# A change to a kernel

A Trainium2 kernel in Tile. Each change is traced through the code before it is run; then its result is given, and at the end why.

## The inputs

From the reference program:

~~~python
kernel_name = 'mk_decoder_postln_d1_seqx_r4_0f63d9'
~~~

The reference program's inputs, by name, type and shape:

~~~text
x: float32 [4, 512, 512]
ctx_1024: float32 [4, 512, 256]
L0_attn_Wq: float32 [512, 512]
L0_attn_Wk: float32 [512, 512]
L0_attn_Wv: float32 [512, 512]
L0_attn_Wo: float32 [512, 512]
L0_attn_rms_w: float32 [512]
L0_xattn_in_proj_w: float32 [512, 256]
L0_xattn_conv_w: float32 [512, 1, 4]
L0_xattn_conv_b: float32 [512]
L0_xattn_x_proj_w: float32 [48, 512]
L0_xattn_dt_proj_w: float32 [512, 16]
L0_xattn_dt_proj_b: float32 [512]
L0_xattn_A_log: float32 [512, 16]
L0_xattn_D: float32 [512]
L0_ffn_router_weight: float32 [64, 512]
L0_ffn_gate_up_proj: float32 [64, 512, 384]
L0_ffn_down_proj: float32 [64, 192, 512]
~~~

## The kernel

This version passes the check below. Parts that the changes do not touch are left out, as marked.

~~~python
from contextlib import ExitStack
import concourse.bass as bass
import concourse.tile as tile
from concourse import mybir
from concourse.bass import IndirectOffsetOnAxis
from concourse._compat import with_exitstack
F32 = mybir.dt.float32
F32R = mybir.dt.float32r
BF16 = mybir.dt.bfloat16
I32 = mybir.dt.int32
AF = mybir.ActivationFunctionType
ALU = mybir.AluOpType
PSUM = bass.MemoryType.PSUM
DRAM = bass.MemoryType.DRAM
B, T, E = 4, 512, 512
H, D = 16, 32
P = 128
NT = T // P
NK = E // P
DM = 256
NS = 16
NE = 64
CAP = 256
NTOK = B * T
FI = 192
ROWS = NTOK + CAP
XW = E + NE
# ... lines 28 to 39 stand in the diff
def kernel_body(ctx: ExitStack, tc: tile.TileContext, i: dict, out: bass.AP):
    nc = tc.nc
    def pool(name, bufs=1, space=None, stack=ctx):
        if space is None:
            return stack.enter_context(tc.tile_pool(name=name, bufs=bufs))
        return stack.enter_context(tc.tile_pool(name=name, bufs=bufs, space=space))
    dram = pool("dram", 1, DRAM)
    cp = pool("const")
    xext = dram.tile([ROWS, XW], F32, name="xext")
    ya = dram.tile([ROWS, E], F32, name="ya")
    slot_ids = dram.tile([NSLOT, 1], I32, name="slot_ids")
    ident = cp.tile([P, P], F32, name="ident")
    nc.sync.dma_start(ident, i["c_ident"])
    ph1 = ExitStack()
# ... lines 54 to 68 stand in the diff
def unordered(tc, writes, x):
    for w in writes[1:]:
        tc.declare_no_dep(x.ins, w.ins, reason="rows differ")
    after(tc, x, writes[0])
# ... lines 73 to 83 stand in the diff
    w1 = pool("w1", 1, stack=st)
    sb = pool("sb1", 1, stack=st)
    ps = pool("ps1", 1, PSUM, stack=st)
    dram = pool("dram1", 1, DRAM, stack=st)
    xdram = dram.tile([B, NS, T], F32, name="xdram")
    def mm(name):
        return ps.tile([P, 512], F32, tag="mm", name=name, bufs=2)
    def ma(name):
        return ps.tile([P, 512], F32, tag="ma", name=name, bufs=1)
    turnn = [0]
    def mp(name, first=False):
        turnn[0] += 1
        if first and turnn[0] % 3:
            return ps.tile([P, 512], F32, tag="st", name=name, bufs=2)
        return ps.tile([P, 512], F32, tag="mp", name=name, bufs=1)
    ctxs = {}
    def load_ctx(b):
        for h in range(2):
            c = sb.tile([P, NT, P], F32, tag="ctx", name="ctx", bufs=CTXB)
            nc.sync.dma_start(c, i["ctx_1024"][b, :, h * P : (h + 1) * P].rearrange("(t p) e -> p t e", p=P))
            ctxs[b, h] = c
    def mf(name):
        return ps.tile([P, 512], F32, tag="mf", name=name, bufs=1)
# ... lines 107 to 110 left out
    def wsplit(name, src):
        hi = w1.tile([P, NK, E], F32R, name=name + "h")
        lo = w1.tile([P, NK, E], F32R, name=name + "l")
        for k in range(0, NK, 2):
            raw = sb.tile([P, NK, SEG], F32, tag="db", name="raw", bufs=RING)
            raw = raw.rearrange("p k l -> p (k l)")[:, 0 : 2 * E].rearrange("p (k e) -> p k e", k=2)
            nc.sync.dma_start(raw, src[:, k : k + 2, :])
            nc.scalar.copy(hi[:, k : k + 2, :], raw)
            nc.gpsimd.tensor_tensor(lo[:, k : k + 2, :], raw, hi[:, k : k + 2, :].bitcast(F32), ALU.subtract)
        return hi, lo
    eps = w1.tile([P, 1], F32, name="eps")
    nc.vector.memset(eps, 1e-5)
    l1pb = w1.tile([P, 1], F32, name="l1pb")
    nc.vector.memset(l1pb, L1P[1])
    l1pt = w1.tile([P, 1], F32, name="l1pt")
    nc.vector.memset(l1pt, 200.0)
    ones1 = w1.tile([P, 1], F32, name="ones1")
    nc.vector.memset(ones1, 1.0)
    winT = w1.tile([P, 2, E], F32, name="winT")
    xpT = w1.tile([P, NK, 48], F32, name="xpT")
    rtT = w1.tile([P, NK, NE], F32, name="rtT")
    dtwS = w1.tile([80, E], F32R, name="dtwS")
    dtS = w1.tile([80, T], F32R, name="dtS")
    nc.gpsimd.memset(dtwS.bitcast(F32), 0.0)
    nc.gpsimd.memset(dtS.bitcast(F32), 0.0)
    def layernorm(dst, src, tmp, ssum, tag):
# ... lines 137 to 161 stand in the diff
        def proj(dst, w):
            n = 0
            for xj, wj in ((xh, w[0]), (xh, w[1]), (xl, w[0])):
# ... lines 165 to 174 stand in the diff
            pr = pq4[:, :, :, 0:8]
            m2 = sb.tile([P, H, 2, 8], F32, tag="m2", name="m2", bufs=1)
            cb = cosT[:, t : t + 1, :].rearrange("p o (j d) -> p o j d", j=2).to_broadcast([P, H, 2, 8])
# ... lines 178 to 206 stand in the diff
            nc.gpsimd.tensor_tensor(k3, k3, kdec.rearrange("p (h o) -> p h o", o=1).to_broadcast([P, H, 32]), ALU.mult)
        qkvs[b, t] = (qT, qTd, kT, kr, v)
        yield
    def attn_b(b, t):
# ... lines 211 to 239 stand in the diff
                kv = sb.tile([P, NK, P], F32, tag="kv", name="kv", bufs=1)
                nc.vector.tensor_tensor(kv, pk3, bdb, ALU.mult)
                kvs[b] = kv
            else:
                nkv = sb.tile([P, E], F32, tag="sm", name="nkv", bufs=2).rearrange("p (g c) -> p g c", g=NK)
# ... lines 245 to 268 stand in the diff
    def prep(b):
        ctxT = sb.tile([P, 2, T], F32, tag="ctxT", name="ctxT", bufs=1)
        if b > 0:
            load_ctx(b)
        for h in range(2):
            c = ctxs.pop((b, h))
# ... lines 275 to 310 stand in the diff
        yield
    halves = {}
    def prep_half(b, h):
        u = us[b]
        cols = slice(h * HL, (h + 1) * HL)
        dt = sb.tile([P, NK, HL], F32, tag="dt", name="dt", bufs=2)
        dtu = sb.tile([P, NK, HL], F32, tag="dtu", name="dtu", bufs=2)
        for k in range(0, NK, 2):
# ... lines 319 to 325 stand in the diff
        for t in (2 * h, 2 * h + 1):
# ... lines 327 to 336 stand in the diff
                halves[b, h] = (dt, dtu, acc)
            yield
    def softplus(dst, src, k):
        ax = sb.tile([P, 2, HL], F32, tag="ax", name="ax", bufs=1)
        e = sb.tile([P, 2, HL], F32, tag="e", name="e", bufs=1)
        pl = sb.tile([P, 2, HL], F32, tag="pl", name="pl", bufs=1)
        mk = sb.tile([P, 2, HL], mybir.dt.uint8, tag="mk", name="mk", bufs=1)
# ... lines 344 to 371 stand in the diff
    dD = wtile("dD", [P, NK], i["L0_xattn_D"].rearrange("(k p) -> p k", p=P), nc.scalar)
    for h in range(2):
        pt = mm("pt_win")
        for k in range(NK):
            nc.tensor.transpose(pt[:, k * P : (k + 1) * P], win[:, k, h * P : (h + 1) * P], ident)
        nc.scalar.copy(winT[:, h, :], pt)
    pt = mm("pt_xp")
    for k in range(NK):
        nc.tensor.transpose(pt[:, k * 48 : (k + 1) * 48], xpw[:, k * P : (k + 1) * P], ident[:48, :48])
    nc.scalar.copy(xpT.rearrange("p k n -> p (k n)"), pt[:, 0 : NK * 48])
    pt = mm("pt_dt")
    for k in range(NK):
        nc.tensor.transpose(pt[0:16, k * P : (k + 1) * P], dtw[:, k, :], ident)
    nc.scalar.copy(dtwS[0:16, :], pt[0:16, :])
    nc.vector.tensor_tensor(dtwS[64:80, :], pt[0:16, :], dtwS[0:16, :].bitcast(F32), ALU.subtract)
# ... lines 387 to 392 stand in the diff
    wk = wsplit("wk", i["L0_attn_Wk"].rearrange("(k p) n -> p k n", p=P))
    wv = wsplit("wv", i["L0_attn_Wv"].rearrange("(k p) n -> p k n", p=P))
    dmT = wtile("dmT", [P, H, P], i["c_dmT"])
    qdec = wtile("qdec", [P, NK, P], i["c_qdec"], nc.scalar)
    kdec = wtile("kdec", [P, H], i["c_kdec"], nc.scalar)
    rck = wtile("rck", [P, NK], i["c_rck"], nc.scalar)
    bdm = wtile("bdm", [P, P], i["c_bd"], nc.scalar)
    wo = wtile("wo", [P, NK, E], i["L0_attn_Wo"].rearrange("(k p) n -> p k n", p=P))
    rw = wtile("rw", [P, NK], i["L0_attn_rms_w"].rearrange("(k p) -> p k", p=P), nc.scalar)
    rt = sb.tile([NE, E], F32, tag="aT", name="rt", bufs=1)
    nc.scalar.dma_start(rt, i["L0_ffn_router_weight"])
    drain(prep(0))
    drain(prep_half(0, 0))
    for k in range(NK):
        nc.vector.tensor_scalar(wo[:, k, :], wo[:, k, :], rw[:, k : k + 1], None, ALU.mult)
    pt = mm("pt_rt")
    for k in range(NK):
        nc.tensor.transpose(pt[:, k * NE : (k + 1) * NE], rt[:, k * P : (k + 1) * P], ident[:NE, :NE])
    nc.scalar.copy(rtT.rearrange("p k n -> p (k n)"), pt[:, 0 : NK * NE])
    tri = w1.tile([P, P], BF16, name="tri")
    nc.gpsimd.dma_start(tri, i["c_tri"])
    onesb = w1.tile([P, P], BF16, name="onesb")
    nc.vector.memset(onesb, 1.0)
    ecol = wtile("ecol", [P, NE], i["c_ecol"])
    tokid = w1.tile([P, B * NT], I32, name="tokid")
    nc.gpsimd.iota(tokid, [[P, B * NT]], base=0, channel_multiplier=1)
    cnt = w1.tile([P, NE], BF16, name="cnt")
    nc.vector.memset(cnt, 0.0)
    ids0 = sb.tile([P, 2 * NE], I32, tag="sz", name="ids0", bufs=2)
    nc.gpsimd.iota(ids0, [[0, NE], [P, 2]], base=NTOK, channel_multiplier=1)
    slot_writes = [nc.sync.dma_start(slot_ids[:].rearrange("(p c) o -> p (c o)", p=P), ids0)]
    zero = sb.tile([P, E], F32, tag="sz", name="zero", bufs=2)
    nc.vector.memset(zero, 0.0)
    for r in range(CAP // P):
        rs = slice(NTOK + r * P, NTOK + (r + 1) * P)
        nc.sync.dma_start(xext[rs, 0:E], zero)
        nc.sync.dma_start(xext[rs, E:XW], zero[:, 0:NE])
        nc.sync.dma_start(ya[rs, :], zero)
    das = []
    for j in range(2):
        da = w1.tile([P, NK, SEG], F32, name=f"da{j}")
        nc.gpsimd.memset(da, 0.0)
# ... lines 435 to 477 stand in the diff
            x2, sz = acc[t - 2 * h], szs[t - 2 * h]
# ... lines 479 to 499 stand in the diff
            return sb.tile([P, NE], dt, tag="r_" + name, name="r_" + name, bufs=1)
        lg = s64("lg")
# ... lines 502 to 524 stand in the diff
        hi = lg
        nc.vector.tensor_scalar(hi, pos, 128.0, 1.0 - 128.0 * 128.0, ALU.is_ge, ALU.mult)
        ok = s64("ok")
        nc.vector.scalar_tensor_tensor(ok, pos, float(CAP), sel, ALU.is_lt, ALU.mult)
        nc.vector.scalar_tensor_tensor(hi, pos, 128.0, hi, ALU.mult, ALU.add)
        nc.vector.tensor_tensor(hi, ecol, hi, ALU.subtract)
        nc.vector.tensor_tensor(hi, hi, ok, ALU.mult)
        v8 = sb.tile([P, 8], F32, tag="v8", name="v8", bufs=1)
        nc.vector.max(v8, hi)
        rows = sb.tile([P, 8], I32, tag="rows", name="rows", bufs=3)
# ... lines 535 to 559 stand in the diff
            if b > 0:
                yield from prep(b)
                yield from prep_half(b, 0)
            yield from prep_half(b, 1)
    at = attn_all()
# ... lines 565 to 590 stand in the diff
    ps = pool("ps2", 1, PSUM, stack=st)
    ids = sb.tile([P, 2 * NE], I32, name="ids")
    ld = nc.sync.dma_start(ids, slot_ids[:].rearrange("(p c) o -> p (c o)", p=P))
    for w in slot_writes:
        after(tc, ld, w)
    gup = i["L0_ffn_gate_up_proj"]
    dwn = i["L0_ffn_down_proj"]
    NC2 = CAP // P
    raw, wts, rows, xts, pss, hs, outs, adds = {}, {}, {}, {}, {}, {}, {}, {}
    def load(e):
        wg = sb.tile([P, NK, 2 * FI], F32, tag="wg", name="wg", bufs=3)
        nc.sync.dma_start(wg, gup[e].rearrange("(k p) f -> p k f", p=P))
        wd = sb.tile([P, 2, E], F32, tag="wd", name="wd", bufs=3)
        nc.sync.dma_start(wd[:, 0, :], dwn[e, 0:P, :])
        nc.sync.dma_start(wd[0:64, 1, :], dwn[e, P:FI, :])
        raw[e] = (wg, wd)
    def gather(e, c):
        x = sb.tile([P, XW], F32, tag="xg", name="xg", bufs=8)
        nc.gpsimd.indirect_dma_start(
            out=x[:], out_offset=None, in_=xext[:],
            in_offset=IndirectOffsetOnAxis(ap=ids[:, 2 * e + c : 2 * e + c + 1], axis=0))
        rows[e, c] = x
    def wsplit(e, part):
# ... lines 614 to 622 left out
        if part in (0, 1):
            ks = slice(2 * part, 2 * part + 2)
            src = wgv[:, ks, :, 0:P]
            nc.scalar.copy(gh[:, ks, 0:2, :], src)
            nc.vector.tensor_tensor(gl[:, ks, 0:2, :], src, gh[:, ks, 0:2, :].bitcast(F32), ALU.subtract)
        elif part == 2:
            src = wgv[:, :, :, P:FI]
            h_ = gh[:, :, 2, :].rearrange("p k (j f) -> p k j f", j=2)
            nc.scalar.copy(h_, src)
            nc.vector.tensor_tensor(gl[:, :, 2, :].rearrange("p k (j f) -> p k j f", j=2), src, h_.bitcast(F32), ALU.subtract)
        elif part == 3:
            nc.scalar.copy(dh[:, 0, :], wd[:, 0, :])
            nc.vector.tensor_tensor(dl[:, 0, :], wd[:, 0, :], dh[:, 0, :].bitcast(F32), ALU.subtract)
        else:
            nc.scalar.copy(dh[0:64, 1, :], wd[0:64, 1, :])
            nc.vector.tensor_copy(dh[64:128, 1, :], wd[0:64, 1, :])
            nc.vector.tensor_tensor(dl[0:64, 1, :], wd[0:64, 1, :], dh[0:64, 1, :].bitcast(F32), ALU.subtract)
    def turn(e):
        pt = []
        for k in range(NK):
            if k % 2 == 0:
                pt.append(ps.tile([P, 2, CAP], F32, tag="pt", name="pt", bufs=2))
            for c in range(NC2):
                nc.tensor.transpose(pt[-1][:, k % 2, c * P : (c + 1) * P], rows[e, c][:, k * P : (k + 1) * P], ident)
        xts[e] = pt
    def xsplit(e):
        pt = xts[e]
        xh = sb.tile([P, NK, CAP], F32R, tag="xh", name="xh", bufs=2)
        xl = sb.tile([P, NK, CAP], F32R, tag="xl", name="xl", bufs=2)
        for k in range(0, NK, 2):
            nc.scalar.copy(xh[:, k : k + 2, :], pt[k // 2])
            nc.vector.tensor_tensor(xl[:, k : k + 2, :], pt[k // 2], xh[:, k : k + 2, :].bitcast(F32), ALU.subtract)
        xts[e] = (xh, xl)
    def up(e, j):
        gh, gl = wts[e][0:2]
        xh, xl = xts[e]
        if j == 0:
            pg = ps.tile([P, 2, CAP], F32, tag="pg", name="pg", bufs=2)
            pm = ps.tile([P, 512], F32, tag="pm", name="pm", bufs=2)
            pss[e] = (pg, pm)
        pg, pm = pss[e]
        dst = (pg[:, 0, :], pg[:, 1, :], pm[:, 0:CAP])[j]
        n = 0
        for wj, xj in ((gh, xh), (gl, xh), (gh, xl)):
            for k in range(NK):
                nc.tensor.matmul(dst, wj[:, k, j, :], xj[:, k, :], start=(n == 0), stop=(n == 3 * NK - 1))
                n += 1
    def act0(e):
        pg, pm = pss[e]
# ... lines 672 to 674 left out
        nc.vector.tensor_tensor(h0, pg[:, 1, :], s0, ALU.mult)
        hs[e] = [h0]
    def act1(e):
        pg, pm = pss[e]
# ... lines 679 to 681 left out
        nc.vector.tensor_tensor(h1[0:64, :], pm[64:128, 0:CAP], s1[64:128, :], ALU.mult)
        hs[e].append(h1)
    def hsplit0(e):
        h0 = hs[e][0]
        h0h = sb.tile([P, CAP], F32R, tag="h0h", name="h0h", bufs=2)
        h0l = sb.tile([P, CAP], F32R, tag="h0l", name="h0l", bufs=2)
        nc.scalar.copy(h0h, h0)
        nc.vector.tensor_tensor(h0l, h0, h0h.bitcast(F32), ALU.subtract)
        hs[e] = [h0h, h0l]
    def hsplit1(e):
        h1 = hs[e].pop()
        h1s = sb.tile([P, CAP], F32R, tag="h1s", name="h1s", bufs=2)
        nc.scalar.copy(h1s[0:64, :], h1[0:64, :])
        nc.vector.tensor_tensor(h1s[64:128, :], h1[0:64, :], h1s[0:64, :].bitcast(F32), ALU.subtract)
        hs[e].append(h1s)
    def down(e, c):
        dh, dl = wts[e][2:4]
        h0h, h0l, h1s = hs[e]
        cs = slice(c * P, (c + 1) * P)
        po = ps.tile([P, E], F32, tag="po", name="po", bufs=2)
# ... lines 702 to 707 left out
    def scatter(e, c):
        yo = sb.tile([P, E], F32, tag="yo", name="yo", bufs=6)
        nc.scalar.activation(yo, outs.pop((e, c)), AF.Copy, scale=rows.pop((e, c))[:, E + e : E + e + 1])
        w = nc.gpsimd.indirect_dma_start(
            out=ya[:], out_offset=IndirectOffsetOnAxis(ap=ids[:, 2 * e + c : 2 * e + c + 1], axis=0),
            in_=yo[:], in_offset=None, compute_op=ALU.add, bounds_check=ROWS - 1, oob_is_err=True)
        adds[e, c] = w
        if e > 0:
            if c == 1:
                tc.declare_no_dep(w.ins, adds[e, 0].ins, reason="rows differ")
            for cc in range(NC2):
                after(tc, w, adds[e - 1, cc])
    steps = ((load, 4), (gather, 3, 0), (gather, 3, 1), (up, 0, 0), (wsplit, 1, 0), (up, 0, 1), (act0, 0), (wsplit, 1, 1),
             (turn, 1), (hsplit0, 0), (xsplit, 1), (up, 0, 2), (wsplit, 1, 2), (act1, 0), (down, -1, 0), (wsplit, 1, 3), (hsplit1, 0),
             (scatter, -1, 0), (down, -1, 1), (wsplit, 1, 4), (scatter, -1, 1))
    with tc.manual_schedule():
        for j in range(-4, NE + 1):
            for f, d, *args in steps:
                if 0 <= j + d < NE:
                    f(j + d, *args)
    eps = sb.tile([P, 1], F32, name="eps2")
    nc.vector.memset(eps, 1e-5)
    tc.keep_in_program_order(nc.scalar.preload_act_table_set("natural_log_exp_and_others"))
    G = 4
    yv = ya[0:NTOK, :].rearrange("(g c p) d -> g p c d", p=P, c=G)
    ov = out.rearrange("b t d -> (b t) d").rearrange("(g c p) d -> g p c d", p=P, c=G)
    fin = []
    for g in range(NTOK // (G * P)):
        a = sb.tile([P, G, E], F32, tag="fa", name="fa", bufs=4)
        ld = (nc.sync, nc.scalar)[g % 2].dma_start(a, yv[g])
        for c in range(NC2):
            after(tc, ld, adds[NE - 1, c])
        fin.append(a)
    for g, a in enumerate(fin):
        mv = sb.tile([P, G, 2], F32, tag="mv", name="mv", bufs=2)
        for c in range(G):
            st6 = sb.tile([P, 6], F32, tag="st6", name="st6", bufs=4)
# ... lines 745 to 751 stand in the diff
        for c in range(G):
            if c % 2:
                nc.vector.tensor_scalar(o[:, c, :], a[:, c, :], mv[:, c, 0:1], r[:, c : c + 1], ALU.subtract, ALU.mult)
            else:
                nc.scalar.activation(o[:, c, :], a[:, c, :], AF.Identity, bias=nb[:, c : c + 1], scale=r[:, c : c + 1])
        (nc.sync, nc.scalar)[g % 2].dma_start(ov[g], o)
_INS = ["x", "ctx_1024", "L0_attn_Wq", "L0_attn_Wk", "L0_attn_Wv", "L0_attn_Wo", "L0_attn_rms_w",
        "L0_xattn_in_proj_w", "L0_xattn_conv_w", "L0_xattn_conv_b", "L0_xattn_x_proj_w", "L0_xattn_dt_proj_w",
        "L0_xattn_dt_proj_b", "L0_xattn_A_log", "L0_xattn_D", "L0_ffn_router_weight", "L0_ffn_gate_up_proj",
        "L0_ffn_down_proj"]
_OUTS = [((4, 512, 512), "float32")]
def _consts():
    import numpy as np
    f = np.float32
    freq = (f(1.0 / 1024.0) ** np.linspace(0.0, 1.0, 8, dtype=f)).astype(f)
    theta = np.arange(T, dtype=f)[:, None] * freq[None, :]
    cos = np.cos(theta.astype(f)).astype(f)
    sin = np.sin(theta.astype(f)).astype(f)
    ct = np.concatenate([cos, cos], 1).reshape(NT, P, 16).transpose(1, 0, 2)
    sn = np.concatenate([-sin, sin], 1).reshape(NT, P, 16).transpose(1, 0, 2)
    start = 2.0 ** (-2.0 ** (-(4 - 3)))
    slopes = np.array([start * start**k for k in range(H)], dtype=f)
    r = np.exp(-slopes).astype(f).astype(np.float64)
    c = np.arange(P)
# ... lines 776 to 778 left out
    dmT = np.where(diff[None] >= 0, r[:, None, None] ** np.maximum(diff, 0)[None], 0.0).astype(f)
    bd = (c[:, None] // 32 == c[None, :] // 32).astype(f)
    rC = (r ** 128.0).astype(f)
    rck = np.stack([np.repeat(rC[4 * g : 4 * g + 4], 32) for g in range(NK)], 1).astype(f)
    q4 = np.stack([np.repeat(qdec[4 * g : 4 * g + 4], 32, axis=0) for g in range(NK)], 1)
    return {
        "c_ident": np.eye(P, dtype=f),
        "c_cos": ct, "c_sin": sn,
        "c_qdec": q4, "c_kdec": kdec.T, "c_rck": rck, "c_bd": bd,
        "c_dmT": dmT.reshape(NK, 4, P, P).transpose(1, 0, 2, 3).reshape(H, P, P).transpose(1, 0, 2),
        "c_tri": (c[:, None] < c[None, :]).astype(f),
        "c_ecol": np.broadcast_to((BIG - 2.0 * np.arange(NE)).astype(f)[None, :], (P, NE)),
    }
def _build(nc, inputs):
    import numpy as np
    arrays, aps = {}, {}
    consts = _consts()
    for name in _INS + list(consts):
        a = np.ascontiguousarray(consts[name] if name in consts else inputs[name])
        arrays[f"in_{name}_dram"] = a
        aps[name] = nc.dram_tensor(f"in_{name}_dram", a.shape, mybir.dt.from_np(a.dtype), kind="ExternalInput").ap()
    outs = [nc.dram_tensor(f"out_{j}_dram", s, mybir.dt.from_np(np.dtype(d)), kind="ExternalOutput").ap()
# ... lines 801 to 804 left out
def kernel(**inputs):
    import concourse.bacc as bacc
    from concourse.bass_utils import run_bass_kernel_spmd
# ... lines 808 to 811 left out
~~~

## The check

Each version is built for the chip and then run in the instruction-level simulator with its race detector on. The run must end, and the outputs must be finite and agree with the reference within bounds. A version can fail by a data race, a semaphore race, a deadlock, NaN or inf, wrong values, a read of memory that it has not written, or a refusal by the build. The simulator fills memory that was never written with NaN and refuses most reads of bytes that still belong to an earlier tile. Tile gives a tile its slot at its first write; tiles of one tag take their slots in the order in which the code first writes them, while other ready work may be reordered; a deadlock over slots is found when the kernel is built. The race detector takes semaphore waits and drains, with what follows from them, as order. Queue order serves between TensorE's matmuls and transposes, except in the row-tile case below; on another engine it does not order a compute instruction's write after an earlier compute instruction's read, whatever the distance. It also counts as data races, when nothing orders them, two engines on one PSUM bank and 32-partition quadrant, reads included; two matmuls from different row tiles of one tiling mode into one bank and quadrant; and two Pool instructions in which different Q7 cores both read or both write the same 16 partitions, the cores being counted from each operand's start partition. A wait on an engine's compute instruction covers its earlier compute instructions. Most reads of SBUF or PSUM bytes last written under another tensor's name are refused, padding included.

## Change 1, to the kernel above

~~~diff
--- before.py
+++ after.py
@@ -28,12 +28,14 @@
 NSLOT = NE * CAP
 BIG = 32768.0
 L1P = (0.5709343914455971, -0.437830540460525, 0.8083043568124023)
-LEAD = 6
-YA = (24,) + (12,) * 7
-YP = (7, 7)
-RATE_F = 0.4
-F0 = 0
-RING = 3
+LEAD = 36
+YA = (46,) + (36,) * 7
+YP = (25, 25)
+HOPA, HOPB = 18, 15
+SLOTS = 2 * B * NS
+RATE_F = (2.6, 3.4)
+FS = (2, 5)
+RING = 4
 CTXB = 1
 SCAT = 1
 @with_exitstack
@@ -54,15 +56,20 @@
     slot_writes = mixer_body(tc, nc, i, pool, ph1, cp, ident, xext, ya, slot_ids)
     ph1.close()
     ffn_body(tc, nc, i, pool, ctx, cp, ident, xext, ya, slot_ids, out, slot_writes)
-def rsqrt_into(nc, pl, dst, var, eps, tag, n=1.0):
+def rsqrt_steps(nc, pl, dst, var, eps, tag, n=1.0):
     w = dst.shape[-1]
     v = pl.tile([P, 2, w], F32, tag=tag + "v", name=tag + "v", bufs=2)
     y, q = v[:, 0, :], v[:, 1, :]
     nc.scalar.activation(y, var, AF.Ln, bias=eps, scale=1.0 / n)
     nc.scalar.activation(y, y, AF.Exp, scale=-0.5)
+    yield
     nc.vector.scalar_tensor_tensor(q, var, n * 1e-5, y, ALU.add, ALU.mult)
     nc.vector.scalar_tensor_tensor(q, q, -0.5 / n, y, ALU.mult, ALU.mult)
     nc.vector.scalar_tensor_tensor(dst, q, 1.5, y, ALU.add, ALU.mult)
+def drain(g, n=10**9):
+    for _ in range(n):
+        if next(g, "end") == "end":
+            return
 def after(tc, a, b, sync=True):
     kind = mybir.DependencyClass.Sync if sync else mybir.DependencyClass.NoSync
     tc.add_manual_dep(a.ins, b.ins.name, mybir.DependencyInfo(kind, mybir.DependencyReason.DATA), reason="order")
@@ -73,11 +80,8 @@
     writes.append(x)
 def silu(tc, nc, *args):
     xs = [nc.scalar.activation(dst, src, AF.Silu) for dst, src in args]
-    with tc.high_priority():
-        y = nc.scalar.preload_act_table_set("natural_log_exp_and_others")
-    for x in xs:
-        after(tc, y, x, sync=False)
-    return y
+    y = nc.scalar.preload_act_table_set("natural_log_exp_and_others")
+    return xs, y
 HL = T // 2
 SEG = HL + 1
 def mixer_body(tc, nc, i, pool, st, cp, ident, xext, ya, slot_ids):
@@ -137,25 +141,27 @@
         ssq = sb.tile([P, 1], F32, tag=tag + "q", name="ssq", bufs=2)
         nc.scalar.activation(tmp, src, AF.Square, bias=ssum, scale=-float(E), accum_out=ssq)
         rs = sb.tile([P, 2], F32, tag=tag + "r", name="lnr", bufs=2)
-        rsqrt_into(nc, sb, rs[:, 0:1], ssq, eps, tag, float(E) ** 3)
+        yield from rsqrt_steps(nc, sb, rs[:, 0:1], ssq, eps, tag, float(E) ** 3)
         nc.vector.tensor_scalar(rs[:, 1:2], ssum, -1.0 / E, rs[:, 0:1], ALU.mult, ALU.mult)
+        yield
         nc.scalar.activation(dst, src, AF.Identity, bias=rs[:, 1:2], scale=rs[:, 0:1])
     def load_x(b, t):
-        xt = sb.tile([P, E], F32, tag="xt", name="xt", bufs=2)
+        xt = sb.tile([P, E], F32, tag="xt", name="xt", bufs=3)
         nc.sync.dma_start(xt, i["x"][b, t * P : (t + 1) * P, :])
         xts[b, t] = xt
     x1s = {}
+    nextx = {}
     kvs = {}
     qkvs = {}
     def attn_a(b, t):
-        if (b, t) not in xts:
-            load_x(b, t)
         xt = xts[b, t]
         pt = ma("pt_x")
         for k in range(NK):
             nc.tensor.transpose(pt[:, k * P : (k + 1) * P], xt[:, k * P : (k + 1) * P], ident)
+        yield
         xh = sb.tile([P, E], F32R, tag="xh", name="xh", bufs=1)
         nc.scalar.copy(xh, pt)
+        yield
         xl = sb.tile([P, E], F32R, tag="xl", name="xl", bufs=1)
         nc.vector.tensor_tensor(xl, pt, xh.bitcast(F32), ALU.subtract)
         yield
@@ -165,10 +171,13 @@
                 for k in range(NK):
                     nc.tensor.matmul(dst, xj[:, k * P : (k + 1) * P], wj[:, k, :], start=(n == 0), stop=(n == 3 * NK - 1))
                     n += 1
+                    if n == 6:
+                        yield
+            yield
         rot = []
         for name, w in (("q", wq), ("k", wk)):
             pq = ma("p" + name)
-            proj(pq, w)
+            yield from proj(pq, w)
             r = sb.tile([P, H, 2, 16], F32, tag=name + "r", name=name + "r", bufs=1 + (name == "k"))
             pq4 = pq.rearrange("p (h j d) -> p h j d", h=H, j=2)
             nc.scalar.copy(r[:, :, :, 8:16], pq4[:, :, :, 8:16])
@@ -178,29 +187,31 @@
             sn = sinT[:, t : t + 1, :].rearrange("p o (j d) -> p o j d", j=2).to_broadcast([P, H, 2, 8])
             nc.vector.tensor_tensor(r[:, :, :, 0:8], pr, cb, ALU.mult)
             nc.vector.tensor_tensor(m2, pr, sn, ALU.mult)
+            yield
             nc.gpsimd.tensor_tensor(r[:, :, :, 0:8], r[:, :, :, 0:8], m2[:, :, ::-1, :], ALU.add)
             rot.append(r.rearrange("p h j d -> p (h j d)"))
-            yield
         pv = ma("pv")
-        proj(pv, wv)
-        v = sb.tile([P, E], F32, tag="v", name="v", bufs=2)
+        yield from proj(pv, wv)
+        v = sb.tile([P, E], F32, tag="v", name="v", bufs=1)
         nc.scalar.copy(v, pv)
         yield
         qr, kr = rot
         pt = ma("pt_q")
         for k in range(NK):
             nc.tensor.transpose(pt[:, k * P : (k + 1) * P], qr[:, k * P : (k + 1) * P], ident)
-        qT = sb.tile([P, E], F32, tag="qT", name="qT", bufs=2)
+        yield
+        qT = sb.tile([P, E], F32, tag="qT", name="qT", bufs=1)
         nc.scalar.copy(qT, pt)
         qTd = None
         if t > 0:
-            qTd = sb.tile([P, E], F32, tag="qTd", name="qTd", bufs=2)
+            qTd = sb.tile([P, E], F32, tag="qTd", name="qTd", bufs=1)
             nc.vector.tensor_tensor(qTd, pt, qdec.rearrange("p g c -> p (g c)"), ALU.mult)
         yield
         pt = ma("pt_k")
         for k in range(NK):
             nc.tensor.transpose(pt[:, k * P : (k + 1) * P], kr[:, k * P : (k + 1) * P], ident)
-        kT = sb.tile([P, E], F32, tag="kT", name="kT", bufs=2)
+        yield
+        kT = sb.tile([P, E], F32, tag="kT", name="kT", bufs=1)
         nc.scalar.copy(kT, pt)
         if t < NT - 1:
             k3 = kr.rearrange("p (h d) -> p h d", h=H)
@@ -211,29 +222,49 @@
         kv = kvs.get(b)
         qT, qTd, kT, kd, v = qkvs.pop((b, t))
         pa = ps.tile([P, 512], F32, tag="pa", name="pa", bufs=1)
-        if t > 0:
-            for g in range(NK):
-                gs = slice(g * P, (g + 1) * P)
-                nc.tensor.matmul(pa[:, gs], kv[:, g, :], qTd[:, gs], start=(g == 0), stop=False, skip_group_check=True)
-        for hh in range(4):
+        def scores(hh):
             hs = slice(hh * 32, hh * 32 + 32)
             sc = mm("sc")
             for g in range(NK):
                 gs = slice(g * P, (g + 1) * P)
                 nc.tensor.matmul(sc[:, gs], kT[hs, gs], qT[hs, gs], start=True, stop=True, tile_position=(hh * 32, 0))
+            return sc
+        def decay(hh, sc):
             sm = sb.tile([P, 512], F32, tag="sm", name="sm", bufs=2)
             nc.vector.tensor_tensor(sm, sc, dmT[:, 4 * hh : 4 * hh + 4, :].rearrange("p h c -> p (h c)"), ALU.mult)
+            return sm
+        def intra(hh, sm):
+            hs = slice(hh * 32, hh * 32 + 32)
             for g in range(NK):
                 gs = slice(g * P, (g + 1) * P)
                 h = 4 * g + hh
                 nc.tensor.matmul(pa[hs, gs], v[:, h * 32 : h * 32 + 32], sm[:, gs],
                                  start=(t == 0 and g == 0), stop=True, skip_group_check=True, tile_position=(0, hh * 32))
-            yield
+        scs, sms = {}, {}
+        for hh in range(6):
+            if hh == 0 and t > 0:
+                for g in range(NK):
+                    gs = slice(g * P, (g + 1) * P)
+                    nc.tensor.matmul(pa[:, gs], kv[:, g, :], qTd[:, gs], start=(g == 0), stop=False, skip_group_check=True)
+            if hh >= 2:
+                intra(hh - 2, sms.pop(hh - 2))
+            if 1 <= hh <= 4:
+                sms[hh - 1] = decay(hh - 1, scs.pop(hh - 1))
+            if hh < 4:
+                scs[hh] = scores(hh)
+            if hh < 5:
+                yield
         if t < NT - 1:
             pk = mm("pk")
             for g in range(NK):
                 gs = slice(g * P, (g + 1) * P)
                 nc.tensor.matmul(pk[:, gs], kd[:, gs], v[:, gs], start=True, stop=True)
+        yield
+        sq = sb.tile([P, E], F32, tag="sm", name="sq", bufs=2)
+        nc.scalar.activation(sq, pa, AF.Square)
+        aT = sb.tile([P, E], F32, tag="aT", name="aT", bufs=1)
+        nc.scalar.copy(aT, pa)
+        if t < NT - 1:
             bdb = bdm.rearrange("p (o c) -> p o c", o=1).to_broadcast([P, NK, P])
             pk3 = pk.rearrange("p (g c) -> p g c", g=NK)
             if t == 0:
@@ -245,24 +276,29 @@
                 nc.vector.tensor_tensor(nkv, pk3, bdb, ALU.mult)
                 nc.gpsimd.tensor_tensor(kv, kv, rck.rearrange("p (g o) -> p g o", o=1).to_broadcast([P, NK, P]), ALU.mult)
                 nc.gpsimd.tensor_tensor(kv, kv, nkv, ALU.add)
-        sq = sb.tile([P, E], F32, tag="sm", name="sq", bufs=2)
-        nc.scalar.activation(sq, pa, AF.Square)
-        aT = sb.tile([P, E], F32, tag="aT", name="aT", bufs=1)
-        nc.scalar.copy(aT, pa)
+        yield
         pss = mm("pss")
         for g in range(NK):
             nc.tensor.matmul(pss[:, 0:1], sq[:, g * P : (g + 1) * P], ones1, start=(g == 0), stop=(g == NK - 1))
+        yield
         rstd = sb.tile([P, 1], F32, tag="rstd", name="rstd", bufs=2)
-        rsqrt_into(nc, sb, rstd, pss[:, 0:1], eps, "rs", float(E))
-        yield
+        rg = rsqrt_steps(nc, sb, rstd, pss[:, 0:1], eps, "rs", float(E))
+        drain(rg, 1)
         po = mm("po")
         for k in range(NK):
             nc.tensor.matmul(po, aT[:, k * P : (k + 1) * P], wo[:, k, :], start=(k == 0), stop=(k == NK - 1))
+            if k == 1:
+                yield
+        drain(rg)
+        yield
         xr = xts.pop((b, t))
+        if (b, t) in nextx:
+            load_x(*nextx[b, t])
         xsum = sb.tile([P, 1], F32, tag="xsum", name="xsum", bufs=2)
         nc.vector.scalar_tensor_tensor(xr, po, rstd, xr, ALU.mult, ALU.add, accum_out=xsum)
+        yield
         x1 = sb.tile([P, E], F32, tag="x1", name="x1", bufs=6)
-        layernorm(x1, xr, x1, xsum, "a")
+        yield from layernorm(x1, xr, x1, xsum, "a")
         x1s[b, t] = x1
         yield
     us, cTs = {}, {}
@@ -275,36 +311,45 @@
             pt = mp("pt_c", b == 0)
             for t in range(NT):
                 nc.tensor.transpose(pt[:, t * P : (t + 1) * P], c[:, t, :], ident)
+            yield
             nc.scalar.copy(ctxT[:, h, :], pt)
-        yield
+            yield
         u = sb.tile([P, NK, T], F32, tag="u", name="u", bufs=1)
         for k in range(NK):
             px = mp("px", b == 0)
             for h in range(2):
                 nc.tensor.matmul(px, winT[:, h, k * P : (k + 1) * P], ctxT[:, h, :], start=(h == 0), stop=(h == 1))
+            yield
             cv = u[:, k, :]
             nc.scalar.activation(cv, px, AF.Identity, bias=convb[:, k : k + 1], scale=convw[:, k, 3:4])
+            yield
             for s in range(1, 4):
                 nc.vector.scalar_tensor_tensor(cv[:, s:], px[:, : T - s], convw[:, k, 3 - s : 4 - s], cv[:, s:], ALU.mult, ALU.add)
             yield
         if b == 0:
-            y = silu(tc, nc, *((u[:, k, :], u[:, k, :]) for k in range(NK)))
+            xs, y = silu(tc, nc, *((u[:, k, :], u[:, k, :]) for k in range(NK)))
+            for x in xs:
+                after(tc, y, x, sync=False)
             after(tc, nc.scalar.activation(aA, aA, AF.Exp), y, sync=False)
             nc.vector.tensor_scalar(aA, aA, -1.0, None, ALU.mult)
         else:
             silu(tc, nc, (u.rearrange("p k l -> p (k l)"), u.rearrange("p k l -> p (k l)")))
+        yield
         pxd = mp("pxd", b == 0)
         for k in range(NK):
             nc.tensor.matmul(pxd[0:48, :], xpT[:, k, :], u[:, k, :], start=(k == 0), stop=(k == NK - 1))
+        yield
         xd = sb.tile([P, NT, P], F32, tag="ctx", name="xd", bufs=CTXB)[0:48].rearrange("p t e -> p (t e)")
         nc.scalar.copy(xd, pxd[0:48, :])
         nc.scalar.copy(dtS[0:16, :], xd[0:16, :])
         nc.scalar.copy(dtS[64:80, :], xd[0:16, :])
         nc.vector.tensor_tensor(dtS[32:48, :], xd[0:16, :], dtS[0:16, :].bitcast(F32), ALU.subtract)
         nc.sync.dma_start(xdram[b], xd[16:32, :])
+        yield
         pct = mp("pct", b == 0)
         for t in range(NT):
             nc.tensor.transpose(pct[:, t * 16 : (t + 1) * 16], xd[32:48, t * P : (t + 1) * P], ident[32:48, 32:48])
+        yield
         cT = sb.tile([P, NT, NS], F32, tag="cT", name="cT", bufs=2)
         nc.scalar.copy(cT.rearrange("p t n -> p (t n)"), pct[:, 0 : NT * NS])
         us[b], cTs[b] = u, cT
@@ -319,7 +364,8 @@
             pd = mp("pd", (b, h) == (0, 0))
             for kk in (k, k + 1):
                 nc.tensor.matmul(pd[:, (kk - k) * HL : (kk - k + 1) * HL], dtwS[:, kk * P : (kk + 1) * P], dtS[:, cols], start=True, stop=True)
-            softplus(dt[:, k : k + 2, :], pd.rearrange("p (k l) -> p k l", k=2), k)
+            yield
+            yield from softplus(dt[:, k : k + 2, :], pd.rearrange("p (k l) -> p k l", k=2), k)
             nc.vector.tensor_tensor(dtu[:, k : k + 2, :], dt[:, k : k + 2, :], u[:, k : k + 2, cols], ALU.mult)
             yield
         acc = []
@@ -327,10 +373,12 @@
             ud = sb.tile([P, 2, HL], F32, tag="e", name="ud", bufs=1).rearrange("p k l -> p (k l)").rearrange("p (k l) -> p k l", k=NK)
             for k in range(NK):
                 nc.scalar.mul(ud[:, k, :], u[:, k, t * P : (t + 1) * P], dD[:, k : k + 1])
+            yield
             pu = mp("pu")
             for k in range(NK):
                 nc.tensor.transpose(pu[:, k * P : (k + 1) * P], ud[:, k, :], ident)
-            a = sb.tile([P, E], F32, tag="acc", name="acc", bufs=5)
+            yield
+            a = sb.tile([P, E], F32, tag="acc", name="acc", bufs=6)
             nc.scalar.copy(a, pu)
             acc.append(a)
             if t % 2:
@@ -344,28 +392,23 @@
         for j in range(2):
             nc.scalar.activation(dst[:, j, :], src[:, j, :], AF.Relu, bias=dtb[:, k + j : k + j + 1])
             nc.scalar.activation(ax[:, j, :], src[:, j, :], AF.Abs, bias=dtb[:, k + j : k + j + 1])
+        yield
         nc.scalar.activation(e, ax, AF.Exp, scale=-1.0)
         nc.scalar.activation(ax, e, AF.Ln, bias=1.0)
         nc.scalar.activation(pl, e, AF.Square, scale=L1P[0], bias=l1pb)
         nc.scalar.activation(mk, e, AF.Relu, scale=-1e4, bias=l1pt)
+        yield
         nc.vector.scalar_tensor_tensor(pl, pl, L1P[2], e, ALU.add, ALU.mult)
         nc.vector.copy_predicated(ax, mk, pl)
         nc.vector.tensor_tensor(dst, ax, dst, ALU.add)
-    def drain(g, n=10**9):
-        for _ in range(n):
-            if next(g, "end") == "end":
-                return
-    def chain(*gs):
-        for g in gs:
-            yield from g
     load_ctx(0)
     win = sb.tile([P, NK, DM], F32, tag="u", name="win", bufs=1)
     nc.scalar.dma_start(win, i["L0_xattn_in_proj_w"].rearrange("(k p) n -> p k n", p=P))
     convw = wtile("convw", [P, NK, 4], i["L0_xattn_conv_w"].rearrange("(k p) o w -> p k (o w)", p=P), nc.scalar)
     convb = wtile("convb", [P, NK], i["L0_xattn_conv_b"].rearrange("(k p) -> p k", p=P))
-    xpw = sb.tile([48, E], F32, tag="qT", name="xpw", bufs=2)
+    xpw = sb.tile([48, E], F32, tag="qT", name="xpw", bufs=1)
     nc.scalar.dma_start(xpw, i["L0_xattn_x_proj_w"])
-    dtw = sb.tile([P, NK, 16], F32, tag="kT", name="dtw", bufs=2)
+    dtw = sb.tile([P, NK, 16], F32, tag="kT", name="dtw", bufs=1)
     nc.sync.dma_start(dtw, i["L0_xattn_dt_proj_w"].rearrange("(k p) n -> p k n", p=P))
     dtb = wtile("dtb", [P, NK], i["L0_xattn_dt_proj_b"].rearrange("(k p) -> p k", p=P), nc.scalar)
     aA = wtile("aA", [P, NK, NS], i["L0_xattn_A_log"].rearrange("(k p) n -> p k n", p=P))
@@ -387,6 +430,7 @@
     nc.scalar.copy(dtwS[32:48, :], pt[0:16, :])
     xts = {}
     load_x(0, 0)
+    load_x(0, 1)
     wq = wsplit("wq", i["L0_attn_Wq"].rearrange("(k p) n -> p k n", p=P))
     cosT = wtile("cosT", [P, NT, 16], i["c_cos"], nc.scalar)
     sinT = wtile("sinT", [P, NT, 16], i["c_sin"], nc.scalar)
@@ -435,43 +479,66 @@
         das.append(da)
     carry = w1.tile([P, NS, NK], F32, name="carry")
     bbs = {}
-    def scan_step(b, h, n):
-        dt, dtu, acc = halves[b, h]
-        cT = cTs[b]
-        if n % 2 == 0:
+    dbs = {}
+    def scan_bb(m):
+        s, n = divmod(m, NS)
+        b, h = divmod(s, 2)
+        if n % 2 == 0 and m < SLOTS:
             bb = sb.tile([P, 2, HL], F32, tag="bb", name="bb", bufs=2)
             nc.sync.dma_start(bb, xdram[b, n : n + 2, h * HL : (h + 1) * HL].rearrange("(o n) l -> o n l", o=1).to_broadcast([P, 2, HL]))
-            bbs[0] = bb
-        da = das[n % 2]
-        for k in range(NK):
-            nc.scalar.activation(da[:, k, 1:SEG], dt[:, k, :], AF.Exp, scale=aA[:, k, n : n + 1])
+            bbs[m // 2] = bb
+    def scan_mul(m):
+        s, n = divmod(m, NS)
+        b, h = divmod(s, 2)
+        dt, dtu, _ = halves[b, h]
         db = sb.tile([P, NK, SEG], F32, tag="db", name="db", bufs=RING)
+        dbs[m] = db
         if h == 0:
             nc.gpsimd.memset(db[:, :, 0], 0.0)
         else:
-            nc.scalar.copy(db[:, :, 0], carry[:, n, :])
-        mul = nc.gpsimd.tensor_tensor(db[:, :, 1:SEG], dtu, bbs[0][:, n % 2 : n % 2 + 1, :].to_broadcast([P, NK, HL]), ALU.mult)
-        s = db
-        nc.vector.tensor_tensor_scan(s.rearrange("p k l -> p (k l)"), da.rearrange("p k l -> p (k l)"),
-                                     db.rearrange("p k l -> p (k l)"), 0.0, ALU.mult, ALU.add)
-        if h == 0:
-            nc.scalar.copy(carry[:, n, :], s[:, :, HL])
-        for j in range(2):
-            pst = ps.tile([P, 512], F32, tag="st", name="pst", bufs=2)
-            for k in range(NK):
-                nc.tensor.transpose(pst[:, k * P : (k + 1) * P], s[:, k, 1 + j * P : 1 + (j + 1) * P], ident)
-            nc.vector.scalar_tensor_tensor(acc[j], pst, cT[:, 2 * h + j, n : n + 1], acc[j], ALU.mult, ALU.add)
-        return mul
+            nc.gpsimd.tensor_copy(db[:, :, 0], carry[:, n, :])
+        nc.gpsimd.tensor_tensor(db[:, :, 1:SEG], dtu, bbs[m // 2][:, n % 2 : n % 2 + 1, :].to_broadcast([P, NK, HL]), ALU.mult)
+    def scan_exp(m, ks):
+        s, n = divmod(m, NS)
+        dt = halves[divmod(s, 2)][0]
+        for k in ks:
+            nc.scalar.activation(das[n % 2][:, k, 1:SEG], dt[:, k, :], AF.Exp, scale=aA[:, k, n : n + 1])
+    def scan_run(m):
+        n, h = m % NS, m // NS % 2
+        db = dbs[m]
+        flat = db.rearrange("p k l -> p (k l)")
+        nc.vector.tensor_tensor_scan(flat, das[n % 2].rearrange("p k l -> p (k l)"), flat, 0.0, ALU.mult, ALU.add)
+    psts = {}
+    def scan_turn(m, j):
+        s = dbs[m]
+        if j == 0 and m // NS % 2 == 0:
+            nc.gpsimd.tensor_copy(carry[:, m % NS, :], s[:, :, HL])
+        pst = ps.tile([P, 512], F32, tag="st", name="pst", bufs=2)
+        for k in range(NK):
+            nc.tensor.transpose(pst[:, k * P : (k + 1) * P], s[:, k, 1 + j * P : 1 + (j + 1) * P], ident)
+        psts[m, j] = pst
+        if j == 1:
+            del dbs[m]
+    def scan_sum(m, j):
+        s, n = divmod(m, NS)
+        b, h = divmod(s, 2)
+        acc = halves[b, h][2]
+        nc.vector.scalar_tensor_tensor(acc[j], psts.pop((m, j)), cTs[b][:, 2 * h + j, n : n + 1], acc[j], ALU.mult, ALU.add)
     def finish(b, h):
         acc = halves[b, h][2]
         szs, pzs = [], []
         for t in (2 * h, 2 * h + 1):
-            pz = mp("pz") if t % 2 else mf("pz")
+            pz = mf("pz")
             for k in range(NK):
                 nc.tensor.transpose(pz[:, k * P : (k + 1) * P], x1s[b, k][:, t * P : (t + 1) * P], ident)
             sz = sb.tile([P, E], F32, tag="sz", name="sz", bufs=2)
             szs.append(sz)
+            yield
+            if t % 2 == 0:
+                nc.scalar.copy(sz, pz)
+                pz = sz
             pzs.append(pz)
+            yield
         silu(tc, nc, *zip(szs, pzs))
         yield
         for t in (2 * h, 2 * h + 1):
@@ -479,21 +546,25 @@
             nc.vector.tensor_tensor(x2, x2, sz, ALU.mult)
             xsum = sb.tile([P, 1], F32, tag="xsum2", name="xsum2", bufs=2)
             nc.vector.scalar_tensor_tensor(x2, x2, 1.0, x1s[b, t], ALU.mult, ALU.add, accum_out=xsum)
-            layernorm(x2, x2, sz, xsum, "b")
-            yield
+            yield
+            yield from layernorm(x2, x2, sz, xsum, "b")
+            yield
+            r0 = b * T + t * P
+            nc.sync.dma_start(xext[r0 : r0 + P, 0:E], x2)
+            nc.sync.dma_start(ya[r0 : r0 + P, :], x2)
             pt = mf("pt_2")
             for k in range(NK):
                 nc.tensor.transpose(pt[:, k * P : (k + 1) * P], x2[:, k * P : (k + 1) * P], ident)
+            yield
             nc.scalar.copy(sz, pt)
+            yield
             plg = mf("plg")
             for k in range(NK):
                 nc.tensor.matmul(plg[:, 0:NE], sz[:, k * P : (k + 1) * P], rtT[:, k, :], start=(k == 0), stop=(k == NK - 1))
+            yield
             wt = sb.tile([P, NE], F32, tag="wt", name="wt", bufs=2)
-            route(b, t, plg, wt)
-            r0 = b * T + t * P
-            nc.sync.dma_start(xext[r0 : r0 + P, 0:E], x2)
+            yield from route(b, t, plg, wt)
             nc.sync.dma_start(xext[r0 : r0 + P, E:XW], wt)
-            nc.sync.dma_start(ya[r0 : r0 + P, :], x2)
             yield
     def route(b, t, plg, wt):
         def s64(name, dt=F32):
@@ -502,23 +573,26 @@
         nc.vector.tensor_copy(lg, plg[:, 0:NE])
         m8 = sb.tile([P, 8], F32, tag="m8", name="m8", bufs=1)
         nc.vector.max(m8, lg)
+        nm = sb.tile([P, 1], F32, tag="nm", name="nm", bufs=1)
+        nc.vector.tensor_scalar(nm, m8[:, 0:1], -1.0, None, ALU.mult)
         rp = s64("rp")
         nc.vector.match_replace(rp, m8, lg, -3.0e38)
         sel = s64("sel", BF16)
         nc.vector.tensor_tensor(sel, lg, rp, ALU.not_equal)
-        nm = sb.tile([P, 1], F32, tag="nm", name="nm", bufs=1)
-        nc.vector.tensor_scalar(nm, m8[:, 0:1], -1.0, None, ALU.mult)
+        yield
         ex = s64("ex")
         se = sb.tile([P, 2], F32, tag="se", name="se", bufs=1)
         nc.scalar.activation(ex, lg, AF.Exp, bias=nm, accum_out=se[:, 0:1])
+        pp = plg[:, NE : 2 * NE]
+        nc.tensor.matmul(pp, tri, sel, start=True, stop=False)
+        nc.tensor.matmul(pp, onesb, cnt, start=False, stop=True)
+        yield
         rs = sb.tile([P, 2], F32, tag="rsm", name="rsm", bufs=1)
         nc.vector.reciprocal(rs[:, 0:1], se[:, 0:1])
         nc.vector.scalar_tensor_tensor(ex, ex, rs[:, 0:1], sel, ALU.mult, ALU.mult, accum_out=se[:, 1:2])
         nc.vector.reciprocal(rs[:, 1:2], se[:, 1:2])
         nc.vector.tensor_scalar(wt, ex, rs[:, 1:2], None, ALU.mult)
-        pp = plg[:, NE : 2 * NE]
-        nc.tensor.matmul(pp, tri, sel, start=True, stop=False)
-        nc.tensor.matmul(pp, onesb, cnt, start=False, stop=True)
+        yield
         nc.vector.tensor_tensor(cnt, cnt, sel, ALU.add)
         pos = rp
         nc.vector.tensor_copy(pos, pp)
@@ -535,25 +609,28 @@
         nc.vector.tensor_scalar(rows, v8, -1.0, BIG, ALU.mult, ALU.add)
         scats.extend((rows, b * NT + t, k) for k in range(8))
     scats = []
-    def scatter(n, behind=None):
+    def scatter(n):
         for rows, j, k in scats[:n]:
             w = nc.gpsimd.indirect_dma_start(
                 out=slot_ids[:], out_offset=IndirectOffsetOnAxis(ap=rows[:, k : k + 1], axis=0),
                 in_=tokid[:, j : j + 1], in_offset=None, bounds_check=NSLOT - 1, oob_is_err=False)
             unordered(tc, slot_writes, w)
-            if behind is not None:
-                after(tc, w, behind, sync=False)
         del scats[:n]
+    tiles = [(b, t) for b in range(B) for t in range(NT)]
+    nextx.update(zip(tiles, tiles[2:]))
     def attn_all():
-        tiles = [(b, t) for b in range(B) for t in range(NT)]
         yield from attn_a(*tiles[0])
         for j, bt in enumerate(tiles):
             gb = attn_b(*bt)
             ga = attn_a(*tiles[j + 1]) if j + 1 < len(tiles) else iter(())
-            for _ in range(6):
-                drain(gb, 1)
+            nb = 0
+            for n in range(HOPA):
                 drain(ga, 1)
+                while nb < (n + 1) * HOPB / HOPA:
+                    drain(gb, 1)
+                    nb += 1
                 yield
+            drain(ga)
             drain(gb)
     def prep_all():
         for b in range(B):
@@ -565,26 +642,57 @@
     pr = prep_all()
     fin = iter(())
     drain(at, LEAD)
-    for s in range(2 * B):
-        b, h = divmod(s, 2)
-        if s > 0:
-            fin = finish(*divmod(s - 1, 2))
-        na, nf, np = 0, 0, 0
-        for n in range(NS):
-            scatter(SCAT, scan_step(b, h, n))
-            while na < YA[s] * (n + 1) / NS:
-                drain(at, 1)
-                na += 1
-            while nf < RATE_F * (n + 1 - F0):
-                drain(fin, 1)
-                nf += 1
-            while np < YP[h] * (n + 1) / NS:
-                drain(pr, 1)
-                np += 1
+    cn = [0, 0]
+    with tc.manual_schedule():
+        scan_bb(0)
+        scan_mul(0)
+        scan_exp(0, range(NK))
+        for m in range(SLOTS + 1):
+            s, n = divmod(m, NS)
+            h = s % 2
+            nf = 0
+            if n == FS[h] and 0 < s:
+                drain(fin)
+                fin = finish(*divmod(s - 1, 2))
+                nfin = 0
+            def others(frac):
+                if m == SLOTS:
+                    return
+                x = (n + frac) / NS
+                while cn[0] < sum(YA[:s]) + YA[s] * x:
+                    drain(at, 1)
+                    cn[0] += 1
+                while cn[1] < sum(YP[i % 2] for i in range(s)) + YP[h] * x:
+                    drain(pr, 1)
+                    cn[1] += 1
+            if m % 2 == 0:
+                scan_bb(m + 2)
+            if m < SLOTS:
+                scan_run(m)
+            if m > 0:
+                scan_turn(m - 1, 0)
+                scan_turn(m - 1, 1)
+            if m + 1 < SLOTS:
+                scan_mul(m + 1)
+                scatter(SCAT)
+                scan_exp(m + 1, (0, 1))
+            others(0.33)
+            if m > 0:
+                scan_sum(m - 1, 0)
+            others(0.5)
+            if m > 0:
+                scan_sum(m - 1, 1)
+            if s > 0 and n >= FS[h]:
+                while nfin < RATE_F[h] * (n - FS[h] + 1):
+                    drain(fin, 1)
+                    nfin += 1
+            if m + 1 < SLOTS:
+                scan_exp(m + 1, (2, 3))
+            others(1.0)
+        drain(at)
         drain(fin)
-    drain(at)
-    drain(finish(B - 1, 1))
-    scatter(len(scats))
+        drain(finish(B - 1, 1))
+        scatter(len(scats))
     return slot_writes
 def ffn_body(tc, nc, i, pool, st, cp, ident, xext, ya, slot_ids, out, slot_writes):
     sb = pool("sb2", 1, stack=st)
@@ -745,7 +853,7 @@
             nc.vector.bn_stats(st6, a[:, c, :])
             nc.vector.bn_aggr(mv[:, c, :], st6)
         r = sb.tile([P, G], F32, tag="lnr", name="lnr", bufs=2)
-        rsqrt_into(nc, sb, r, mv[:, :, 1], eps, "ln")
+        drain(rsqrt_steps(nc, sb, r, mv[:, :, 1], eps, "ln"))
         nb = sb.tile([P, G], F32, tag="lnb", name="lnb", bufs=2)
         nc.vector.scalar_tensor_tensor(nb, mv[:, :, 0], -1.0, r, ALU.mult, ALU.mult)
         o = sb.tile([P, G, E], F32, tag="fo", name="fo", bufs=2)
~~~

### Trace

1. The hunks, in diff order.
   - Constants: LEAD 36, YA sums to 298, YP 25, FS (2, 5), RATE_F (2.6, 3.4), RING 4.
   - `rsqrt_steps` and `drain` replace `rsqrt_into`. `silu` loses its order edges for b > 0.
   - `layernorm` yields. `xt` has 3 slots and `nextx` is new.
   - `attn_a`, `attn_b`: more yields, a score/decay/intra skew; `v`, `qT`, `qTd`, `kT` drop to 1 slot.
   - `prep`, `prep_half`, `softplus`: yields; `acc` has 6 slots.
   - The scan splits into `scan_bb/mul/exp/run/turn/sum`; the carry moves to Pool.
   - `finish`, `route`: yields, `pz` on `mf` only, DMAs moved.
   - The main loop runs under `tc.manual_schedule()`; the last rsqrt is drained.

2. Space. `db` gains one slot of 4*257*4 = 4112 bytes per partition; `xt` and `acc` gain 2048 each, 8208 in all. `v`, `qT`, `qTd`, `kT` give back 4 * 2048 = 8192. Net growth is 16 bytes, 32 with padding. PSUM tags stay mm 2, ma 1, st 2, mp 1, mf 1, pa 1: eight banks. The total cannot be formed; the growth is tiny.

3. Does `halves` exist when `scan_mul(m+1)` enters a new segment? `prep` yields 4+12+5 = 21 times and `prep_half` 8+6 = 14. So halves[0,1] is set by drain 14, [1,0] by 49, [1,1] by 63, [2,0] by 98, [3,0] by 147. `scan_mul(32)` runs in m=31 before `others`; by the end of m=30 the bound is 25+25*15/16 = 48.4, so 49 drains. At m=63 there are 99, at m=95 there are 149. All suffice, the first exactly. `scan_bb(32)` at m=30 needs `xdram[1]`, stored by drain 33.

4. Is a `dt` slot overwritten too early? halves[3,1] takes the slot of [2,1]. Its Relu runs in drain 149, reached in `others(1.0)` of m=94, whose bound is 148.4; `others(0.5)` reaches 148. The last read of [2,1] is `scan_exp(95, (2, 3))`, emitted just before that call. `scan_mul(95)` came earlier. The order holds.

5. Scan ring. At m the code emits run(m), both turns of m-1, mul(m+1), exp(m+1). `das[(m+1)%2]` was last read by run(m-1). At m=0 `scan_bb(2)` takes slot 1; at m=2 `scan_bb(4)` takes slot 0 after mul(0) and mul(1). At m=128 run, mul and exp are skipped and turn(127) and its sums remain. `carry[:,15]` is written in turn(15) at m=16 and read by mul(31). Both copies are Pool on SBUF from partition 0, so each core touches its own 16 partitions. The Trainium skill's GPSIMD page says consecutive Pool instructions are no barrier between cores; here no core reads another's partitions, and the tracked tile accesses order the pair.

6. Attention with one slot. `attn_a` yields 3+3+3+3+4 = 16 times (`proj` yields at n == 6 and after its loop). `v` is rewritten in its 12th segment; by then `attn_b` has had 10 segments, and its last `v` reads, `intra(3)` and `pk`, lie in segment 6. `qT` and `kT` are last read by scores(3) in segment 4, before segments 14 and 16. `attn_b` has 14 yields against HOPB 15. `sc` alternates two banks; scores(2) follows decay(0), a VectorE read that separates row tiles 0 and 64. `po` takes the bank of `pk`, already read, while `pss` stays for `drain(rg)`.

7. x1. Each tile takes 18 hops after the first 16. finish(0,0) at m=21 needs tile 3, set at hop 16+54+16 = 86; 36+58 = 94 are done. finish(3,0) needs 302 and has 310. Tile 6 takes slot 0 in m=40, after the transposes of finish(0,1) at its drains 1 and 3. `acc` for (1,1) reuses (0,0) in segment 2, after finish(0,0) ended in segment 1.

8. finish. There are 5+11+11 = 27 yields. `pz` for even t is copied to `sz`, freeing `mf` for the odd one; silu reads that before `pt_2`. In `route`, `lg` is read before `pp` starts in the same bank; `start=True` clears bits, not data, as the Trainium skill's PSUM page says, and no group is open there.

9. `rows` has 3 slots, eight scatters per tile, one per m. rows1 is written at m=25, rows2 at 28, rows3 at 39, rows4 at 44, with period 32. Scatters run 26-33, 34-41, 42-49, 50-57, so rows4 finds slot 0 free. rows13 is written at m=121; its scatters start at 122 and stop at 126, `m + 1 < SLOTS`, so three remain. rows14 has all eight left. `drain(finish(B - 1, 1))` then writes rows15 (slot of rows12, done at 121) and rows16, which needs rows13 released. Those three scatters are emitted afterwards, by `scatter(len(scats))`.

10. Is that a deadlock? rows16 is a VectorE write; the pending scatters are on the Pool queue, and the printed `finish` puts no Pool instruction ahead of them that depends on rows16. With order kept per engine, Pool issues them and the slot frees. With one total order over all engines it would block.

11. The same shape occurs earlier: `load_ctx(b)` for b > 0 emits two loads of tag `ctx` with CTXB 1, and the second precedes the transposes of the first in text. The second blocks the SP queue; the PE transposes need only the first load and lie ahead of anything depending on later SP loads. Per engine this resolves. The page on Tile speaks of dispatch to engines; the printed lines do not define `manual_schedule` further.

12. Tables and DMAs. `silu` for b > 0 and in `finish` now lies in the manual section, where ScalarE order puts the preload after it; b == 0 keeps its edges. The `x2` stores precede `route`, which does not write `x2`; `wt` is stored after. `load_x` of tile j+2 takes the slot of j-1, whose Identity read is emitted already. The `at` generator ends by 304 of 334 permitted hops, so nothing is missing.

13. Weighing. Values, PSUM and slots close with the counts above. The riskiest access is the write of rows16 over rows13 (with the `ctx` pair), closed by `scatter(len(scats))` on the independent Pool queue. The remaining risk is a deadlock over slots, if the manual section were one total order. The forecast is a pass, with that as the chief reserve.

Verdict before the run: it passes the check (chance of passing: 66 in 100).

### Result

The version passed the check.

## Why change 1 passed

A near version deadlocked:

~~~text
DeadlockException: Deadlock detected!
Tile xt_1971 (needed by I-1972, InstDMACopy from kernel.py::150) is waiting for a slot of tag 'xt' (without tag= or offset=, a tile's tag is its name) of pool 'sb1' (bufs=2); all of that tag's slots are held by xt_1216, xt_1558.
Tile pz_1849 (needed by I-1850, InstMatmult from kernel.py::533) is waiting for a slot of tag 'mp' of pool 'ps1' (bufs=1); all of that tag's slots are held by pd_1839.
If the tiles on a line above must be live at the same time, raise bufs= for their tag or give some of them another tag.
  line 913, in kernel: arrays = _build(nc, inputs)
  line 906, in _build: with tile.TileContext(nc) as tc:
~~~

From that version to this one (the hunks that bear on the fault; 6 others are left out):

~~~diff
--- before.py
+++ after.py
@@ -147,5 +147,5 @@
         nc.scalar.activation(dst, src, AF.Identity, bias=rs[:, 1:2], scale=rs[:, 0:1])
     def load_x(b, t):
-        xt = sb.tile([P, E], F32, tag="xt", name="xt", bufs=2)
+        xt = sb.tile([P, E], F32, tag="xt", name="xt", bufs=3)
         nc.sync.dma_start(xt, i["x"][b, t * P : (t + 1) * P, :])
         xts[b, t] = xt
@@ -529,9 +529,13 @@
         szs, pzs = [], []
         for t in (2 * h, 2 * h + 1):
-            pz = mp("pz") if t % 2 else mf("pz")
+            pz = mf("pz")
             for k in range(NK):
                 nc.tensor.transpose(pz[:, k * P : (k + 1) * P], x1s[b, k][:, t * P : (t + 1) * P], ident)
             sz = sb.tile([P, E], F32, tag="sz", name="sz", bufs=2)
             szs.append(sz)
+            yield
+            if t % 2 == 0:
+                nc.scalar.copy(sz, pz)
+                pz = sz
             pzs.append(pz)
             yield
~~~

Under `tc.manual_schedule()` the order in which generators are drained matters. The tight place is the single `mp` slot, shared by `prep` and `prep_half`, which now yield between a PSUM write and its read. `finish` now uses `pz = mf("pz")` only, a tag that no `prep` code takes, and `nc.scalar.copy(sz, pz)` frees the slot before the second `pz`.

In the near version, `pz = mp("pz") if t % 2 else mf("pz")` met a `pd` that was written and not yet read. The near version's rates are not printed; with the `YP` above, 36 drains of `pr` have run by `others(0.5)` of m=22 (25 + 25*6.5/16 = 35.16), and the 36th writes `pd` and yields. The drains of `finish` then emitted both `pz` and likely the `silu`. With that `YP`, the Relu and Abs that release `pd` come only at m=23, behind that `silu` on ScalarE. So `pz_1849` waited on `pd_1839`, as the message says; the ScalarE leg is likely, since it is not named.

The `xt_1971` line, with both slots held, is likely a follow-on. With `bufs=3` the load takes the slot of tile j-1, whose last read is already emitted.

The kernel before the change also had `mp("pz")`, but called `softplus` straight after `pd`, without a yield or manual section. The slot rule comes from the message; the values of m are counted with the `YP` of the version that passed.

On a chip. No chip run of this version is shown, and a pass in the simulator leaves that open.

The trace in hindsight. The forecast was right, but the trace never tested `mp` across generators. Step 8 saw "`pz` for even t is copied to `sz`, freeing `mf`" without asking why `mp` was left; step 12 closed `xt` correctly.

Step 7 is false twice. "36+58 = 94 are done": `others(0.5)` at m=21 gives 46 + 36*5.5/16 = 58.4, so 59 and 95. "has 310": 262 + 12.4 = 274.4, so 275 and 311. Both still suffice.

Steps 10 and 11 rest on a guess that order is kept per engine; the pass settles the `rows` and `ctx` deadlock doubts for this build.

To carry over. When generators gain yields between a PSUM write and its read and are interleaved under a manual schedule, check each single-slot tag used by more than one generator: count the drains and see whether the read that frees the slot is emitted behind an instruction that needs the new tile.
